# Dynamic convolution, linear attention, FP8 feed-forward and Fourier layers over image quads

A Trainium2 kernel in raw Bass, and a series of changes to it. Each change is traced through the code, then its result is given.

Each trip of the `q` loop takes four images, transposes them into `T` as 96 channel rows by 3136 tokens, and passes them through two mixed-weight convolutions, attention, two FP8 feed-forward layers and a Fourier block, with a layer norm ahead of the last four. The PE writes matmuls and transposes into the eight PSUM banks of `P`; ACT and the Vector engine empty them, gpsimd writes padding and constant rows, and the sync engine moves the images in and out. Outside the convolutions and the Fourier block, work goes by chunks of 448 tokens, and banks and half buffers alternate by chunk index. Each hand-over is a `Signal`, whose `at(q, n)` gives `q * self.per + n`, so wherever `at` is used `per` must equal the increments of one trip. Buffers such as `H1`, `YT` and `Hf` are written again on every trip, so the signals also hold a new writer behind earlier readers.

## The inputs

The reference program's inputs, by name, type and shape:

~~~text
x: float32 [32, 56, 56, 24]
L0_conv_Wr: float32 [24, 4]
L0_conv_br: float32 [4]
L0_conv_Wpw: float32 [4, 24, 96]
L0_conv_bpw: float32 [4, 96]
L0_conv_Wdw: float32 [4, 3, 3, 96]
L0_conv_bdw: float32 [4, 96]
L0_conv_Wpwl: float32 [4, 96, 24]
L0_conv_bpwl: float32 [4, 24]
L0_conv_g1: float32 [96]
L0_conv_b1: float32 [96]
L0_conv_m1: float32 [96]
L0_conv_v1: float32 [96]
L0_conv_g2: float32 [96]
L0_conv_b2: float32 [96]
L0_conv_m2: float32 [96]
L0_conv_v2: float32 [96]
L0_conv_g3: float32 [24]
L0_conv_b3: float32 [24]
L0_conv_m3: float32 [24]
L0_conv_v3: float32 [24]
L1_conv_Wr: float32 [24, 4]
L1_conv_br: float32 [4]
L1_conv_Wpw: float32 [4, 24, 96]
L1_conv_bpw: float32 [4, 96]
L1_conv_Wdw: float32 [4, 3, 3, 96]
L1_conv_bdw: float32 [4, 96]
L1_conv_Wpwl: float32 [4, 96, 24]
L1_conv_bpwl: float32 [4, 24]
L1_conv_g1: float32 [96]
L1_conv_b1: float32 [96]
L1_conv_m1: float32 [96]
L1_conv_v1: float32 [96]
L1_conv_g2: float32 [96]
L1_conv_b2: float32 [96]
L1_conv_m2: float32 [96]
L1_conv_v2: float32 [96]
L1_conv_g3: float32 [24]
L1_conv_b3: float32 [24]
L1_conv_m3: float32 [24]
L1_conv_v3: float32 [24]
L2_attn_Wqkv: float32 [24, 72]
L2_attn_bqkv: float32 [72]
L2_attn_Wff: float32 [24, 24]
L2_attn_bff: float32 [24]
L2_ffn_W1: float32 [96, 24]
L2_ffn_b1: float32 [96]
L2_ffn_W2: float32 [24, 96]
L2_ffn_b2: float32 [24]
L3_attn_w1: float32 [48, 24]
L3_attn_bn1_gamma: float32 [48]
L3_attn_bn1_beta: float32 [48]
L3_attn_bn1_mean: float32 [48]
L3_attn_bn1_var: float32 [48]
L3_attn_r: float32 [48, 48]
L3_attn_i: float32 [48, 48]
L3_attn_rb: float32 [48]
L3_attn_ib: float32 [48]
L3_attn_w2: float32 [24, 48]
L3_attn_bn2_gamma: float32 [24]
L3_attn_bn2_beta: float32 [24]
L3_attn_bn2_mean: float32 [24]
L3_attn_bn2_var: float32 [24]
L3_ffn_W1: float32 [96, 24]
L3_ffn_b1: float32 [96]
L3_ffn_W2: float32 [24, 96]
L3_ffn_b2: float32 [24]
~~~

## The kernel

This version passes the check below. Parts that the changes do not touch are left out, as marked.

~~~python
from contextlib import ExitStack
import concourse.bass as bass
from concourse import mybir
import numpy as np
F32 = mybir.dt.float32
F16 = mybir.dt.float16
F8 = mybir.dt.float8e5
ALU = mybir.AluOpType
ACT = mybir.ActivationFunctionType
AX = mybir.AxisListType
HW = 56
TOK = HW * HW
CH = 24
QI = 4
R = QI * CH
HID = 96
NT = QI * HID // 128
E = 4
CK = 448
NCK = TOK // CK
BLK = 112
NB = TOK // BLK
BPG = CK // BLK
SR = 14
NS = HW // SR
PITCH = 64
PADW = HW + 2
LB = 14
LN_N = TOK // LB
FH = 48
K1 = HW // 2 + 1
HDIM = 4
PE_TAPS = (0, 1, 2)
VE_TAPS = tuple(t for t in range(9) if t not in PE_TAPS)
NTAP = 9
DCOL = NTAP + 2 + CH
PACKS = {
# ... lines 38 to 51 left out
def size(shape):
    return int(np.prod(shape))
class Signal:
    def __init__(self, sem, per_quad):
        self.sem, self.per = sem, per_quad
    def at(self, q, n):
        return q * self.per + n
def build(nc, x, packs, out):
    NQ = x.shape[0] // QI
    x_v = x.rearrange("b h w c -> b (h w c)").rearrange("b (p f) -> b p f", p=BLK)
    out_v = out.rearrange("b h w c -> b (h w c)").rearrange("b (p f) -> b p f", p=BLK)
    BF = NB * CH
    with ExitStack() as ctx:
        def sb(name, shape, dt=F32):
            return ctx.enter_context(nc.sbuf_tensor(name, list(shape), dt))
        def sig(name, per_quad):
            return Signal(ctx.enter_context(nc.semaphore(name)), per_quad)
# ... lines 69 to 94 left out
        T = sb("T", [R, TOK])
        D = sb("D", [128, TOK])
        SQ = sb("SQ", [R, TOK])
        Y = sb("Y", [R + 1, 64 * HW])
# ... lines 99 to 130 left out
        YT = arena[0:BLK, reg1:reg1 + NB * (R + 1)].rearrange("p (b n) -> p b n", b=NB)
# ... lines 132 to 135 left out
        UV = arena[0:R, 0:58 * 112].rearrange("p (s n) -> p s n", s=58)
        WT = arena[0:2 * K1, 0:HW * R].rearrange("p (x n) -> p x n", x=HW)
# ... lines 138 to 143 left out
        S2 = D[0:2 * HW, 0:K1 * R].rearrange("p (k n) -> p k n", k=K1)
        P = ctx.enter_context(nc.psum_tensor("P", [128, 8, 512], F32))
        def rows2(p0, p1, bank):
            return P[p0:p1, bank:bank + 2, :].rearrange("p b (r w) -> p (b r) w", w=PITCH)[:, 0:SR, 0:HW]
        par_loaded = {k: sig(f"par_{k}_loaded", 0) for k in PACKS}
        xin_loaded = sig("xin_loaded", 16 * QI)
        out_stored = sig("out_stored", 16)
        consts_set = sig("consts_set", 0)
        setup_act = sig("setup_act", 0)
        setup_vec = sig("setup_vec", 0)
        pads_zero = sig("pads_zero", 1)
        fpads_zero = sig("fpads_zero", 1)
        in_tp = sig("in_transposed", NCK)
        in_evac = sig("in_evacuated", NCK)
        chain_v = sig("vector_chain", 0)
        pw_ready = sig("pooled_weights_ready", 2)
        lg_psum = sig("logits_in_psum", 2)
        lg_ready = sig("logits_ready", 2)
        rw_ready = sig("routing_ready", 2)
        cw_ready = sig("conv_weights_ready", 2)
        NU = NS * NT
        h1_psum = sig("h1_in_psum", 2 * NU)
        h1_ready = sig("h1_ready", 2 * NU)
        dw_psum = sig("dw_in_psum", 2 * NU)
        dw_taken = sig("dw_taken", 2 * NU)
        acc_ready = sig("acc_ready", 2 * NU)
        h2_ready = sig("h2_ready", 2 * NU)
        cv_psum = sig("conv_out_in_psum", 2 * NS)
        cv_added = sig("conv_out_added", 2 * NS)
        cen_psum = sig("centred_in_psum", 4 * NCK)
        d_ready = sig("centred_ready", 4 * NCK)
        sq_ready = sig("squares_ready", 4 * NCK)
        var_psum = sig("variance_in_psum", 4)
        sd_ready = sig("deviation_ready", 4)
        rs_ready = sig("rstd_ready", 4)
        rs_psum = sig("rstd_in_psum", 4 * NCK)
        y_ready = sig("normalised_ready", 4 * NCK)
        yt_psum = sig("yt_in_psum", NCK)
        yt_ready = sig("yt_ready", NCK)
        gram_psum = sig("gram_in_psum", 1)
        att_v = sig("attention_vector_step", 5)
        att_p = sig("attention_tensor_step", 4)
        at_psum = sig("attention_in_psum", NCK)
        at_added = sig("attention_added", NCK)
        f1_psum = sig("ffn_hidden_in_psum", 2 * NCK)
        f1_half = sig("ffn_hidden_half", 2 * NCK)
        f1_bias = sig("ffn_hidden_biased", 2 * NCK)
        f1_ready = sig("ffn_hidden_ready", 2 * NCK)
        f2_psum = sig("ffn_out_in_psum", 2 * NCK)
        f2_half = sig("ffn_out_half", 2 * NCK)
        f2_bias = sig("ffn_out_biased", 2 * NCK)
        f2_added = sig("ffn_added", 2 * NCK)
        NX, NA, NSG, NW, NBI, NTR, NFO = 14, 12, 8, 6, 8, 12, 7
        hf_psum = sig("fourier_hidden_in_psum", NX)
# ... lines 198 to 204 left out
        sp_relu = sig("spectrum_rectified", NSG)
        uv_ready = sig("folded_spectrum_ready", NSG)
        s2_psum = sig("projected_in_psum", NW)
        s2_ready = sig("projected_ready", NW)
        wf_psum = sig("second_idft_in_psum", NBI)
        wf_act = sig("second_idft_by_act", NBI // 2)
        wf_vec = sig("second_idft_by_vec", NBI // 2)
        wt_psum = sig("turned_in_psum", NTR)
        wt_act = sig("turned_by_act", NTR // 2)
        wt_vec = sig("turned_by_vec", NTR // 2)
        fo_psum = sig("fourier_out_in_psum", NFO)
        fo_added = sig("fourier_added", NFO)
        ot_psum = sig("out_in_psum", NCK)
        ot_act = sig("out_by_act", 4)
        ot_vec = sig("out_by_vec", 3)
        waits_passed = sig("waits_passed", 0)
        def stand(eng):
            eng.sem_inc(waits_passed.sem)
        def hold(eng, signal, value):
            eng.wait_ge(signal.sem, value)
            stand(eng)
        tok_j = T[:, :].rearrange("c (p j) -> c j p", j=NB)
        T_xy = T[:, :].rearrange("c (y x) -> c x y", x=HW)
        Y_x = Y[:, :].rearrange("c (y x) -> c x y", x=HW)
        block = ctx.enter_context(nc.Block())
        @block.sync
        def _(sp):
            def load(q):
                for i in range(QI):
                    sp.dma_start(xin[:, :, CH * i:CH * (i + 1)],
                                 x_v[bass.ds(q * QI + i, 1), :, :].rearrange("b p (j c) -> (b p) j c", c=CH)
                                 ).then_inc(xin_loaded.sem, 16)
            sp.dma_start(pack_t["a"][:, :], packs["a"]).then_inc(par_loaded["a"].sem, 16)
            load(0)
            sp.dma_start(pack_t["b"][:, :], packs["b"]).then_inc(par_loaded["b"].sem, 16)
            def store(q):
                sp.wait_ge(ot_act.sem, ot_act.at(q, 4))
                sp.wait_ge(ot_vec.sem, ot_vec.at(q, 3))
                sp.dma_start(out_v[bass.ds(q * QI, QI), :, :].rearrange("b p f -> p b f"), xout[:, :, :]).then_inc(out_stored.sem, 16)
            if NQ > 1:
                with sp.Fori(0, NQ - 1) as q:
                    sp.wait_ge(in_tp.sem, in_tp.at(q, NCK))
                    load(q + 1)
                    store(q)
            store(NQ - 1)
            sp.wait_ge(out_stored.sem, 16 * (NQ + 1))
        @block.gpsimd
        def _(pool_e):
            pool_e.sem_inc(out_stored.sem, 16)
            for n, (dst, value) in enumerate(((Y[0:R, TOK:], 0.0), (Y[R:R + 1, :], 1.0), (eps[:, 0:1], 1e-5), (eps[:, 1:2], 1e-3))):
                pool_e.memset(dst, value).then_inc(consts_set.sem, 1)
                pool_e.wait_ge(consts_set.sem, n + 1)
            with pool_e.Fori(0, NQ) as q:
                hold(pool_e, in_evac, in_evac.at(q, NCK))
                for j in range(NT):
                    pool_e.memset(H1[:, j, 0:PADW:PADW - 1, :], 0.0)
                    last = pool_e.memset(H1[:, j, 1:1 + HW, 0:PADW:PADW - 1], 0.0)
                last.then_inc(pads_zero.sem, 1)
                hold(pool_e, cv_added, cv_added.at(q, 2 * NS))
                pool_e.memset(YT[:, :, R:R + 1], 1.0).then_inc(pads_zero.sem, 1)
                hold(pool_e, f2_added, f2_added.at(q, NCK))
                pool_e.memset(Hf[:, :, HW:64], 0.0).then_inc(fpads_zero.sem, 1)
        pads_zero.per = 2
        @block.tensor
        def _(pe):
            def input_transposes(q):
                pe.wait_ge(xin_loaded.sem, xin_loaded.at(q, 16 * QI))
                for g in range(NCK):
                    if g >= 4:
                        pe.wait_ge(in_evac.sem, in_evac.at(q, g - 3))
                    for s in range(BPG):
                        j = BPG * g + s
                        last = pe.transpose(P[0:R, g % 4, BLK * s:BLK * (s + 1)],
                                            xin[:, j, :], par["ident"][0:BLK, 0:BLK])
                    last.then_inc(in_tp.sem, 1)
            def router(q, L):
                pe.wait_ge(pw_ready.sem, pw_ready.at(q, L + 1))
                for n in range(1 + NT):
                    last = pe.matmul(P[:, 6, E * n:E * (n + 1)], par["sel"][0:R, 128 * n:128 * (n + 1)],
                                     pw[:, :], start=True, stop=True)
                last.then_inc(lg_psum.sem, 1)
            def conv(q, L):
                U0 = L * NU
                def pw1(s, j):
                    u = NT * s + j
                    if u >= 2:
                        pe.wait_ge(h1_ready.sem, h1_ready.at(q, U0 + u - 1))
                    for h, (r0, n) in enumerate(((0, 8), (8, 6))):
                        t0 = (SR * s + r0) * HW
                        last = pe.matmul(P[:, 2 * (u % 2) + h, 0:n * PITCH].rearrange("p (r w) -> p r w", w=PITCH)[:, :, 0:HW],
# ... lines 295 to 310 left out
                def pw2(s):
                    pe.wait_ge(h2_ready.sem, h2_ready.at(q, U0 + NT * (s + 1)))
                    if s >= 1:
                        pe.wait_ge(cv_added.sem, cv_added.at(q, L * NS + s))
                    for j in range(NT):
                        for h, (r0, n) in enumerate(((0, 8), (8, 6))):
# ... lines 317 to 331 left out
            def layer_norm(q, n):
                N0 = n * NCK
                for c in range(NCK):
                    if c >= 4:
                        pe.wait_ge(d_ready.sem, d_ready.at(q, N0 + c - 3))
                    pe.matmul(P[0:R, c % 4, 0:CK], par["cen"][0:R, :], T[:, CK * c:CK * (c + 1)],
                              start=True, stop=True).then_inc(cen_psum.sem, 1)
                for b in range(LB):
                    if b % 2 == 0:
                        pe.wait_ge(sq_ready.sem, sq_ready.at(q, N0 + b // 2 + 1))
                    last = pe.matmul(P[0:LB * QI, 4, 0:LN_N], par["selv"][0:R, b, :],
                                     SQ[:, LN_N * b:LN_N * (b + 1)], start=(b == 0), stop=(b == LB - 1))
                last.then_inc(var_psum.sem, 1)
                pe.wait_ge(rs_ready.sem, rs_ready.at(q, n + 1))
                for c in range(NCK):
                    if c >= 4:
                        pe.wait_ge(y_ready.sem, y_ready.at(q, N0 + c - 3))
                    for h in range(2):
                        last = pe.matmul(P[0:R, c % 4, LN_N * h:LN_N * (h + 1)],
                                         par["selb"][0:LB * QI, 2 * c + h, :], rstd[:, :], start=True, stop=True)
                    last.then_inc(rs_psum.sem, 1)
            def attention(q):
                def gram(g):
                    pe.wait_ge(yt_ready.sem, yt_ready.at(q, g + 1))
                    for b in range(BPG * g, BPG * (g + 1)):
                        last = pe.matmul(P[0:R + 1, 6, 0:R + 1], YT[:, b, :], YT[:, b, :],
                                         start=(b == 0), stop=(b == NB - 1))
                    return last
                pe.wait_ge(pads_zero.sem, pads_zero.at(q, 2))
                for g in range(NCK):
                    pe.wait_ge(y_ready.sem, y_ready.at(q, g + 1))
                    if g >= 2:
                        pe.wait_ge(yt_ready.sem, yt_ready.at(q, g - 1))
                    for s in range(BPG):
                        b = BPG * g + s
                        last = pe.transpose(P[0:BLK, 4 + g % 2, R * s:R * (s + 1)],
                                            Y[0:R, BLK * b:BLK * (b + 1)], par["ident"][0:R, 0:R])
                    last.then_inc(yt_psum.sem, 1)
                    if g >= 1:
                        gram(g - 1)
                gram(NCK - 1).then_inc(gram_psum.sem, 1)
                pe.wait_ge(att_v.sem, att_v.at(q, 1))
                pe.matmul(P[0:R, 7, 0:CH], Gm[:, 0:R], par["wva"][0:R + 1, :], start=True, stop=True)
                pe.matmul(P[0:R, 7, 32:32 + CH], par["s97"][0:R + 1, :], att[:, 0, 0:CH],
                          start=True, stop=True).then_inc(att_p.sem, 1)
                pe.wait_ge(att_v.sem, att_v.at(q, 2))
                pe.matmul(P[0:R, 7, 64:64 + CH], par["wkbd"][0:R, :], att[0:R, 1, 0:CH],
                          start=True, stop=True).then_inc(att_p.sem, 1)
                pe.wait_ge(att_v.sem, att_v.at(q, 3))
                pe.matmul(P[0:R, 7, 96:96 + CH + 1], bd[:, 0, :], par["wqt"][0:R, :],
                          start=True, stop=True).then_inc(att_p.sem, 1)
                pe.wait_ge(att_v.sem, att_v.at(q, 4))
                pe.matmul(P[0:R, 7, 128:128 + CH], bd[:, 1, :], par["wff"][0:R, :], start=True, stop=True)
                pe.matmul(P[0:R, 7, 160:161], par["wffbd"][0:R, :], att[0:R, 4, CH:CH + 1],
                          start=True, stop=True).then_inc(att_p.sem, 1)
                pe.wait_ge(att_v.sem, att_v.at(q, 5))
                for c in range(NCK):
                    if c >= 4:
                        pe.wait_ge(at_added.sem, at_added.at(q, c - 3))
                    pe.matmul(P[0:R, c % 4, 0:CK], bd[:, 2, :], Y[0:R, CK * c:CK * (c + 1)],
                              start=True, stop=True).then_inc(at_psum.sem, 1)
            def ffn(q, L):
                C0 = L * NCK
                def second(c):
                    pe.wait_ge(f1_ready.sem, f1_ready.at(q, C0 + c + 1))
                    if c >= 2:
                        pe.wait_ge(f2_half.sem, f2_half.at(q, C0 + c - 1))
                    stand(pe)
                    for j in range(NT):
                        last = pe.matmul(P[0:R, 6 + c % 2, 0:CK], w2q[L][:, j, :],
                                         h8[:, c % 2, CK * j:CK * (j + 1)], start=(j == 0), stop=(j == NT - 1))
                    last.then_inc(f2_psum.sem, 1)
                for c in range(NCK):
                    pe.wait_ge(y_ready.sem, y_ready.at(q, (1 + 2 * L) * NCK + c + 1))
                    if c == 0:
                        pe.wait_ge(y_ready.sem, y_ready.at(q, (2 + 2 * L) * NCK))
                    if c >= 2:
                        pe.wait_ge(f1_half.sem, f1_half.at(q, C0 + c - 1))
                    stand(pe)
                    for j in range(NT):
                        last = pe.matmul(P[:, 3 * (c % 2) + j, 0:CK], w1q[L][:, 128 * j:128 * (j + 1)],
                                         y8[:, CK * c:CK * (c + 1)], start=True, stop=True)
                    last.then_inc(f1_psum.sem, 1)
                    if c >= 1:
                        second(c - 1)
                second(NCK - 1)
            def fourier(q):
                pe.wait_ge(y_ready.sem, y_ready.at(q, 3 * NCK))
                for g in range(NX):
                    if g >= 4:
                        pe.wait_ge(hf_ready.sem, hf_ready.at(q, g - 3))
# ... lines 423 to 430 left out
                for g in range(NA):
# ... lines 432 to 435 left out
                    for s in range(8):
                        for ri, m in enumerate(("dr", "di")):
                            last = pe.matmul(P[64 * ri:64 * (ri + 1), 4 + g % 4, 2 * K1 * s:2 * K1 * (s + 1)],
                                             Hf[:, 8 * g + s, :], par[m][:, :], start=True, stop=True)
# ... lines 440 to 450 left out
                for g in range(NW):
                    k_end = min(5 * g + 5, K1)
                    pe.wait_ge(uv_ready.sem, uv_ready.at(q, (2 * k_end - 1) // 8 + 1))
                    if g >= 4:
                        pe.wait_ge(s2_ready.sem, s2_ready.at(q, g - 3))
# ... lines 456 to 468 left out
                    for k in range(4 * g, k_end):
                        o = 2 * HW * (k % 4)
                        last = pe.matmul(P[0:R, g % 4, o:o + 2 * HW], S2[:, k, :], par["g"][0:2 * HW, k, :],
                                         start=True, stop=True)
                    last.then_inc(wf_psum.sem, 1)
                pe.wait_ge(wf_act.sem, wf_act.at(q, NBI // 2))
                pe.wait_ge(wf_vec.sem, wf_vec.at(q, NBI // 2))
                for g in range(NTR):
                    if g >= 4:
                        pe.wait_ge(wt_act.sem, wt_act.at(q, (g - 4) // 2 + 1))
                        if g >= 5:
                            pe.wait_ge(wt_vec.sem, wt_vec.at(q, (g - 5) // 2 + 1))
                    stand(pe)
                    for xx in range(5 * g, min(5 * g + 5, HW)):
                        o = R * (xx % 5)
                        last = pe.transpose(P[0:2 * K1, 4 + g % 4, o:o + R], Wf[:, xx, :], par["ident"][0:R, 0:R])
                    last.then_inc(wt_psum.sem, 1)
                pe.wait_ge(wt_act.sem, wt_act.at(q, NTR // 2))
                pe.wait_ge(wt_vec.sem, wt_vec.at(q, NTR // 2))
                for g in range(NFO):
                    if g >= 4:
                        pe.wait_ge(fo_added.sem, fo_added.at(q, g - 3))
                    for s in range(8):
                        last = pe.matmul(P[0:R, g % 4, HW * s:HW * (s + 1)], WT[:, 8 * g + s, :],
                                         par["ir"][0:2 * K1, :], start=True, stop=True)
                    last.then_inc(fo_psum.sem, 1)
            def output_transposes(q):
# ... lines 496 to 505 left out
                pe.wait_ge(ot_vec.sem, ot_vec.at(q, 3))
            pe.wait_ge(par_loaded["a"].sem, 16)
            pe.wait_ge(par_loaded["b"].sem, 16)
            pe.wait_ge(consts_set.sem, 4)
            pe.wait_ge(setup_vec.sem, 1)
            with pe.Fori(0, NQ) as q:
                input_transposes(q)
                for L in range(2):
                    router(q, L)
                    conv(q, L)
                pe.wait_ge(cv_added.sem, cv_added.at(q, 2 * NS))
                layer_norm(q, 0)
                attention(q)
                pe.wait_ge(at_added.sem, at_added.at(q, NCK))
                layer_norm(q, 1)
                ffn(q, 0)
                pe.wait_ge(f2_added.sem, f2_added.at(q, NCK))
                layer_norm(q, 2)
                fourier(q)
                pe.wait_ge(fo_added.sem, fo_added.at(q, NFO))
                layer_norm(q, 3)
                ffn(q, 1)
                pe.wait_ge(f2_added.sem, f2_added.at(q, 2 * NCK))
                output_transposes(q)
        @block.scalar
        def _(act):
            def setup():
                act.wait_ge(par_loaded["a"].sem, 16)
                act.wait_ge(par_loaded["b"].sem, 16)
                act.wait_ge(consts_set.sem, 4)
                for L in range(2):
                    act.activation(tiny[:, 16 * L:16 * L + 6].rearrange("p (a b) -> p a b", a=NT),
                                   par[f"bn{L}"][:, :, :, 3], ACT.Sqrt, bias=eps[:, 1:2]).then_inc(setup_act.sem, 1)
                    act.activation(tiny[0:R, 16 * L + 6:16 * L + 7], par[f"bn3{L}"][0:R, 3:4], ACT.Sqrt,
                                   bias=eps[0:R, 1:2]).then_inc(setup_act.sem, 1)
                    act.activation(tiny[:, 32 + CH * L:32 + CH * (L + 1)], par[f"bn3f{L}"][:, 1, :], ACT.Sqrt,
                                   bias=eps[:, 1:2]).then_inc(setup_act.sem, 1)
                act.activation(tiny[0:R, 80:81], par["fbn2"][0:R, 3:4], ACT.Sqrt, bias=eps[0:R, 0:1]).then_inc(setup_act.sem, 1)
                act.activation(tiny[0:R, 96:96 + 2 * CH], par["fbn2f"][0:R, 1, :], ACT.Sqrt,
                               bias=eps[0:R, 0:1]).then_inc(setup_act.sem, 1)
                act.activation(par["fbn1"][0:R + 1, 3, :], par["fbn1"][0:R + 1, 3, :], ACT.Sqrt,
                               bias=eps[0:R + 1, 0:1]).then_inc(setup_act.sem, 1)
            def copy_in(q):
                for g in range(NCK):
                    act.wait_ge(in_tp.sem, in_tp.at(q, g + 1))
                    act.activation(tok_j[:, BPG * g:BPG * (g + 1), :], P[0:R, g % 4, 0:CK].rearrange("p (s n) -> p s n", s=BPG),
                                   ACT.Copy, accum_out=part[:, g:g + 1]).then_inc(in_evac.sem, 1)
            def conv(q, L):
                U0 = L * NU
                act.wait_ge(lg_ready.sem, lg_ready.at(q, L + 1))
                act.activation(rw[:, :], rw[:, :], ACT.Sigmoid).then_inc(rw_ready.sem, 1)
                act.wait_ge(cw_ready.sem, cw_ready.at(q, L + 1))
                if L == 0:
                    act.wait_ge(pads_zero.sem, pads_zero.at(q, 1))
                def relu1(s, j):
                    u = NT * s + j
                    act.wait_ge(h1_psum.sem, h1_psum.at(q, U0 + u + 1))
                    act.activation(H1[:, j, 1 + SR * s:1 + SR * (s + 1), 1:1 + HW], rows2(0, 128, 2 * (u % 2)),
                                   ACT.Relu, bias=biasA[:, j, 1:2], scale=bns[L][:, j, 1:2]).then_inc(h1_ready.sem, 1)
                def relu2(u):
                    s, j = u // NT, u % NT
                    act.wait_ge(acc_ready.sem, acc_ready.at(q, U0 + u + 1))
                    if s >= 2:
                        act.wait_ge(cv_psum.sem, cv_psum.at(q, L * NS + s - 1))
                    act.activation(h2[:, s % 2, j, :], acc[:, u % 2, :], ACT.Relu, bias=biasA[:, j, 0:1],
                                   scale=bns[L][:, j, 0:1]).then_inc(h2_ready.sem, 1)
                for j in range(NT):
                    relu1(0, j)
                for s in range(NS):
                    for j in range(NT):
                        if s + 1 < NS:
                            relu1(s + 1, j)
                        u = NT * s + j
                        if u >= 1:
                            relu2(u - 1)
                relu2(NU - 1)
            def layer_norm(q, n):
                for c in range(NCK):
                    act.wait_ge(d_ready.sem, d_ready.at(q, n * NCK + c + 1))
                    act.activation(SQ[:, CK * c:CK * (c + 1)], D[0:R, CK * c:CK * (c + 1)], ACT.Square).then_inc(sq_ready.sem, 1)
                act.wait_ge(var_psum.sem, var_psum.at(q, n + 1))
                act.activation(sdev[:, :], P[0:LB * QI, 4, 0:LN_N], ACT.Sqrt, bias=eps[0:LB * QI, 0:1]).then_inc(sd_ready.sem, 1)
            def attention(q):
                act.wait_ge(pads_zero.sem, pads_zero.at(q, 2))
                for g in range(NCK):
                    act.wait_ge(yt_psum.sem, yt_psum.at(q, g + 1))
                    act.activation(YT[:, BPG * g:BPG * (g + 1), 0:R], P[0:BLK, 4 + g % 2, 0:BPG * R].rearrange("p (s n) -> p s n", s=BPG),
                                   ACT.Copy).then_inc(yt_ready.sem, 1)
            def ffn(q, L):
                C0 = L * NCK
                def out_half(c):
                    act.wait_ge(f2_psum.sem, f2_psum.at(q, C0 + c + 1))
                    if c >= 2:
                        act.wait_ge(f2_bias.sem, f2_bias.at(q, C0 + c - 1))
                    act.activation(o16[:, 0, c % 2, :], P[0:R, 6 + c % 2, 0:CK], ACT.Copy).then_inc(f2_half.sem, 1)
                for c in range(NCK):
                    act.wait_ge(f1_psum.sem, f1_psum.at(q, C0 + c + 1))
                    if c >= 2:
                        act.wait_ge(f1_bias.sem, f1_bias.at(q, C0 + c - 1))
                    act.activation(f16a[:, c % 2, :].rearrange("p (j n) -> p j n", j=NT),
                                   P[:, 3 * (c % 2):3 * (c % 2) + NT, 0:CK], ACT.Copy).then_inc(f1_half.sem, 1)
                    if c >= 1:
                        out_half(c - 1)
                out_half(NCK - 1)
# ... lines 610 to 673 left out
        def _(ve):
            links = [0]
            def link(ins, q=None):
                links[0] += 1
                ins.then_inc(chain_v.sem, 1)
                ve.wait_ge(chain_v.sem, links[0] if q is None else q * LINKS + links[0])
            def setup():
                ve.wait_ge(par_loaded["a"].sem, 16)
                ve.wait_ge(par_loaded["b"].sem, 16)
                for L in range(2):
                    ve.tensor_copy(w1q[L][:, :], par[f"w1{L}"][0:R, :], saturate=False)
# ... lines 685 to 725 left out
            def router(q, L):
                if L == 0:
                    ve.wait_ge(in_evac.sem, in_evac.at(q, NCK))
                link(ve.tensor_reduce(pool[:, :], part[:, 0:(NCK if L == 0 else NS)], AX.X, ALU.add), q)
                ve.tensor_scalar(pw[:, :], par[f"wr{L}"][0:R, :], pool[:, :], 1.0 / TOK, ALU.mult, ALU.mult).then_inc(pw_ready.sem, 1)
                ve.wait_ge(lg_psum.sem, lg_psum.at(q, L + 1))
                ve.tensor_tensor(rw[:, :], P[:, 6, 0:16], par[f"br{L}"][:, :], ALU.add).then_inc(lg_ready.sem, 1)
                ve.wait_ge(rw_ready.sem, rw_ready.at(q, L + 1))
                ve.tensor_tensor(mixd[:, :, :, :], par[f"wd{L}"][:, :, :, :],
                                 rw[:, E:16].rearrange("p (j e) -> p j e", j=NT).unsqueeze(2).broadcast_to([128, NT, DCOL, E]), ALU.mult)
                link(ve.tensor_tensor(mixk[:, :, :], par[f"wkx{L}"][0:R, :, :],
                                      rw[0:R, 0:E].unsqueeze(1).broadcast_to([R, HID + 1, E]), ALU.mult), q)
                ve.tensor_reduce(Dm[:, :, :].rearrange("p j t -> p (j t)"), mixd[:, :, :, :].rearrange("p j t e -> p (j t) e"), AX.X, ALU.add)
                link(ve.tensor_reduce(Wks[:, :], mixk[:, :, :], AX.X, ALU.add), q)
                ve.tensor_tensor(Wk1[:, :].rearrange("p (i m) -> p i m", i=QI), Wks[:, 0:HID].unsqueeze(1).broadcast_to([R, QI, HID]),
                                 par["maskI"][0:R, :].unsqueeze(2).broadcast_to([R, QI, HID]), ALU.mult)
                ve.tensor_tensor(Wk2[:, :, :].rearrange("p j (i f) -> p j i f", i=QI),
                                 Dm[:, :, NTAP + 2:].unsqueeze(2).broadcast_to([128, NT, QI, CH]),
                                 ms3[L][:, :, :].rearrange("p j (i f) -> p j i f", i=QI), ALU.mult)
                for j in range(NT):
                    for k, tap in enumerate(PE_TAPS):
                        ve.tensor_scalar(diag[:, j, k, :], par["ident"][:, :], Dm[:, j, tap:tap + 1], None, ALU.mult)
                ve.tensor_scalar(bias3[:, :], Wks[:, HID:HID + 1], bn3s[L][:, 0:1], bn3s[L][:, 1:2], ALU.mult, ALU.add)
                link(ve.tensor_tensor(biasA[:, :, :], Dm[:, :, NTAP:NTAP + 2], bns[L][:, :, :], ALU.mult), q)
                ve.tensor_tensor(biasA[:, :, :], biasA[:, :, :], bnc[L][:, :, :], ALU.add).then_inc(cw_ready.sem, 1)
            def conv(q, L):
                U0 = L * NU
                def taps(s, j):
                    u = NT * s + j
                    a = acc[:, u % 2, :].rearrange("p (r w) -> p r w", w=HW)
                    ve.wait_ge(dw_psum.sem, dw_psum.at(q, U0 + u + 1))
                    ve.wait_ge(h1_ready.sem, h1_ready.at(q, U0 + NT * min(s + 1, NS - 1) + j + 1))
                    if u >= 2:
                        ve.wait_ge(h2_ready.sem, h2_ready.at(q, U0 + u - 1))
                    for k, tap in enumerate(VE_TAPS):
                        r, c = SR * s + tap // 3, tap % 3
                        ins = ve.scalar_tensor_tensor(a, H1[:, j, r:r + SR, c:c + HW], Dm[:, j, tap:tap + 1],
                                                      rows2(0, 128, 4) if k == 0 else a, ALU.mult, ALU.add)
                        if k == 0:
                            ins.then_inc(dw_taken.sem, 1)
                            ve.wait_ge(dw_taken.sem, dw_taken.at(q, U0 + u + 1))
                        elif k < len(VE_TAPS) - 1:
                            link(ins, q)
                        else:
                            ins.then_inc(acc_ready.sem, 1)
                def add(s):
                    t = T[:, SR * s * HW:SR * (s + 1) * HW].rearrange("p (r w) -> p r w", w=HW)
                    ve.wait_ge(cv_psum.sem, cv_psum.at(q, L * NS + s + 1))
                    ve.scalar_tensor_tensor(t, rows2(0, R, 6), bias3[:, :], t, ALU.add, ALU.add,
                                            accum_out=part[:, s:s + 1]).then_inc(cv_added.sem, 1)
                for s in range(NS):
                    for j in range(NT):
                        taps(s, j)
                    if s >= 1:
                        add(s - 1)
                add(NS - 1)
                ve.wait_ge(cv_added.sem, cv_added.at(q, (L + 1) * NS))
            def layer_norm(q, n, fp8):
                N0 = n * NCK
                for c in range(NCK):
                    ve.wait_ge(cen_psum.sem, cen_psum.at(q, N0 + c + 1))
                    ve.tensor_copy(D[0:R, CK * c:CK * (c + 1)], P[0:R, c % 4, 0:CK]).then_inc(d_ready.sem, 1)
                ve.wait_ge(sd_ready.sem, sd_ready.at(q, n + 1))
                ve.reciprocal(rstd[:, :], sdev[:, :]).then_inc(rs_ready.sem, 1)
                for c in range(NCK):
                    ve.wait_ge(rs_psum.sem, rs_psum.at(q, N0 + c + 1))
                    if fp8:
                        stand(ve)
                    dst = y8 if fp8 else Y
                    ve.tensor_tensor(dst[0:R, CK * c:CK * (c + 1)], D[0:R, CK * c:CK * (c + 1)], P[0:R, c % 4, 0:CK],
                                     ALU.mult, saturate=False).then_inc(y_ready.sem, 1)
            def attention(q):
                def to_blocks(n, src):
                    return ve.tensor_tensor(bd[:, n, :].rearrange("p (i c) -> p i c", i=QI), src.unsqueeze(1).broadcast_to([R, QI, CH]),
                                            par["maskI"][0:R, :].unsqueeze(2).broadcast_to([R, QI, CH]), ALU.mult)
                ve.wait_ge(gram_psum.sem, gram_psum.at(q, 1))
                link(ve.tensor_tensor(Gm[:, :], P[0:R + 1, 6, 0:R + 1], par["m97"][0:R + 1, :], ALU.mult), q)
                ve.tensor_scalar(att[:, 0, 0:CH], par["wva"][0:R + 1, :], Gm[:, R:R + 1], None, ALU.mult).then_inc(att_v.sem, 1)
                ve.wait_ge(att_p.sem, att_p.at(q, 1))
                ve.tensor_copy(att[0:R, 2, 0:CH], P[0:R, 7, 32:32 + CH])
                ve.tensor_copy(att[0:R, 1, 0:CH], P[0:R, 7, 0:CH]).then_inc(att_v.sem, 1)
                ve.wait_ge(att_p.sem, att_p.at(q, 2))
                ve.wait_ge(att_v.sem, att_v.at(q, 2))
                link(ve.scalar_tensor_tensor(att[0:R, 3, 0:CH], att[0:R, 2, 0:CH], par["bk"][0:R, :], P[0:R, 7, 64:64 + CH], ALU.mult, ALU.add), q)
                link(ve.tensor_tensor(att[0:R, 3, 0:CH], att[0:R, 3, 0:CH], par["hmask"][0:R, :], ALU.mult), q)
                to_blocks(0, att[0:R, 3, 0:CH]).then_inc(att_v.sem, 1)
                ve.wait_ge(att_p.sem, att_p.at(q, 3))
                link(ve.tensor_copy(att[0:R, 4, 0:CH + 1], P[0:R, 7, 96:96 + CH + 1]), q)
                to_blocks(1, att[0:R, 4, 0:CH]).then_inc(att_v.sem, 1)
                ve.wait_ge(att_p.sem, att_p.at(q, 4))
                ve.tensor_tensor(cA[:, :], P[0:R, 7, 160:161], par["bff"][0:R, :], ALU.add)
                to_blocks(2, P[0:R, 7, 128:128 + CH]).then_inc(att_v.sem, 1)
                ve.wait_ge(att_v.sem, att_v.at(q, 5))
                for c in range(NCK):
                    t = T[:, CK * c:CK * (c + 1)]
                    ve.wait_ge(at_psum.sem, at_psum.at(q, c + 1))
                    ve.scalar_tensor_tensor(t, P[0:R, c % 4, 0:CK], cA[:, :], t, ALU.add, ALU.add).then_inc(at_added.sem, 1)
            def ffn(q, L):
                C0 = L * NCK
                def out_add(c):
                    ve.wait_ge(f2_half.sem, f2_half.at(q, C0 + c + 1))
                    ve.tensor_scalar(o16[:, 1, c % 2, :], o16[:, 0, c % 2, :], qb[L][0:R, NT:NT + 1], None, ALU.add).then_inc(f2_bias.sem, 1)
                    ve.wait_ge(f2_bias.sem, f2_bias.at(q, C0 + c + 1))
                    t = T[:, CK * c:CK * (c + 1)]
                    ve.tensor_tensor(t, t, o16[:, 1, c % 2, :], ALU.add).then_inc(f2_added.sem, 1)
                for c in range(NCK):
                    ve.wait_ge(f1_half.sem, f1_half.at(q, C0 + c + 1))
                    for j in range(NT):
                        last = ve.tensor_scalar(f16b[:, c % 2, CK * j:CK * (j + 1)], f16a[:, c % 2, CK * j:CK * (j + 1)],
                                                qb[L][:, j:j + 1], 0.0, ALU.add, ALU.max)
                    last.then_inc(f1_bias.sem, 1)
                    ve.wait_ge(f1_bias.sem, f1_bias.at(q, C0 + c + 1))
                    if c >= 2:
                        ve.wait_ge(f2_psum.sem, f2_psum.at(q, C0 + c - 1))
                    stand(ve)
                    ve.tensor_copy(h8[:, c % 2, :], f16b[:, c % 2, :], saturate=False).then_inc(f1_ready.sem, 1)
                    if c >= 1:
                        out_add(c - 1)
                out_add(NCK - 1)
            def fourier(q):
                for g in range(1, NA, 2):
                    ve.wait_ge(ya_psum.sem, ya_psum.at(q, g + 1))
                    ve.tensor_copy(Y2[:, :, :, 8 * g:8 * g + 8].rearrange("p k j c -> p c j k"),
                                   P[:, 4 + g % 4, 0:16 * K1].rearrange("p (c j k) -> p c j k", c=8, j=2)).then_inc(ya_vec.sem, 1)
                def fold(g):
                    n = min(8, 2 * K1 - 8 * g)
                    ve.wait_ge(sp_relu.sem, sp_relu.at(q, g + 1))
                    ins = []
                    for k, op in ((0, ALU.add), (1, ALU.subtract)):
                        ins.append(ve.scalar_tensor_tensor(UV[:, 8 * g:8 * g + n, HW * k:HW * (k + 1)],
                                                           m24[g % 2][:, k, 0:n * HW].rearrange("p (s w) -> p s w", w=HW), 0.0,
                                                           m13[:, g % 2, k, 0:n * HW].rearrange("p (s w) -> p s w", w=HW), ALU.max, op))
                    ins[-1].then_inc(uv_ready.sem, 1)
                for g in range(NSG):
                    n = min(8, 2 * K1 - 8 * g)
                    ve.wait_ge(sp_act.sem, sp_act.at(q, g + 1))
                    if g >= 2:
                        ve.wait_ge(uv_ready.sem, uv_ready.at(q, g - 1))
                    xi = P[0:R, 2 * (g % 2):2 * (g % 2) + 2, :].rearrange("p b (s w) -> p (b s) w", w=128)[:, 0:n, HW:2 * HW]
                    rd, idg = par["fri"][0:R, 0:1], par["fri"][0:R, 1:2]
                    for dst, k, sc in ((m13[:, g % 2, 0], 0, fneg[:, 1:2]), (m24[g % 2][:, 0], 0, idg),
                                       (m13[:, g % 2, 1], 1, rd), (m24[g % 2][:, 1], 1, fneg[:, 0:1])):
                        last = ve.scalar_tensor_tensor(dst[:, 0:n * HW].rearrange("p (s w) -> p s w", w=HW), xi, sc,
                                                       pp[:, g % 2, k, 0:n * HW].rearrange("p (s w) -> p s w", w=HW), ALU.mult, ALU.add)
                    last.then_inc(sp_sum.sem, 1)
                    if g >= 1:
                        fold(g - 1)
                fold(NSG - 1)
                for g in range(1, NBI, 2):
                    n = min(4, K1 - 4 * g)
# ... lines 876 to 887 left out
            def copy_out(q):
                ve.wait_ge(out_stored.sem, out_stored.at(q, 16))
                for g in range(1, NCK, 2):
                    ve.wait_ge(ot_psum.sem, ot_psum.at(q, g + 1))
                    ve.tensor_copy(xout[:, :, :].rearrange("p i (j c) -> p j i c", c=CH)[:, BPG * g:BPG * (g + 1), :, :],
                                   P[0:BLK, g % 4, 0:BPG * R].rearrange("p (s i c) -> p s i c", s=BPG, i=QI)).then_inc(ot_vec.sem, 1)
            setup()
            LINKS = 2 * (4 + NU * (len(VE_TAPS) - 2)) + 4
            before = links[0]
            with ve.Fori(0, NQ) as q:
                for L in range(2):
                    router(q, L)
                    conv(q, L)
                layer_norm(q, 0, False)
                attention(q)
                layer_norm(q, 1, True)
                ffn(q, 0)
                layer_norm(q, 2, False)
                fourier(q)
                layer_norm(q, 3, True)
                ffn(q, 1)
                copy_out(q)
            assert links[0] - before == LINKS, (links[0] - before, LINKS)
def _shape_constants():
    row_i, row_c = np.arange(R) // CH, np.arange(R) % CH
    hid_i = np.arange(NT * 128) // HID
    same = (row_i[:, None] == row_i[None, :]).astype(np.float32)
    c = {"ident": np.eye(128), "maskI": (row_i[:, None] == np.arange(QI)[None, :])}
    c["sel"] = np.concatenate([same, np.zeros((R, 128 - R)), row_i[:, None] == hid_i[None, :]], axis=1)
    m2 = hid_i[:, None] == row_i[None, :]
# ... lines 918 to 951 left out
def _parameters(a):
# ... lines 953 to 955 left out
    def tiles(v):
        return v.reshape(NT, 128, *v.shape[1:]).swapaxes(0, 1)
# ... lines 958 to 962 left out
    for L in range(2):
# ... lines 964 to 966 left out
        p[f"br{L}"] = np.tile(g["br"], (128, 4))
# ... lines 968 to 975 left out
        p[f"bn3f{L}"] = np.tile(np.stack([g["g3"], g["v3"]])[None], (128, 1, 1))
# ... lines 977 to 994 left out
    p["fbn1"] = np.tile(np.stack([np.tile(m["bn1_" + k], QI) for k in ("gamma", "beta", "mean", "var")])[None], (R + 1, 1, 1))
    p["fri"] = np.tile(np.stack([np.diagonal(m["r"]), np.diagonal(m["i"]), m["rb"], m["ib"]], axis=1), (2, 1))
    p["fw2"] = blocks(m["w2"].T, 2)
    p["fbn2f"] = np.tile(np.stack([np.tile(m["bn2_gamma"], 2), np.tile(m["bn2_var"], 2)])[None], (R, 1, 1))
# ... lines 999 to 1007 left out
def kernel(**inputs):
# ... lines 1009 to 1016 left out
    for key, items in PACKS.items():
        arrays[f"in_pack_{key}"] = _pack(items, vals)
        packs[key] = nc.dram_tensor(f"in_pack_{key}", arrays[f"in_pack_{key}"].shape, F32, kind="ExternalInput").ap()
    x_ap = nc.dram_tensor("in_x", x.shape, F32, kind="ExternalInput").ap()
    out_ap = nc.dram_tensor("out_y", x.shape, F32, kind="ExternalOutput").ap()
# ... lines 1022 to 1025 left out
~~~

## The check

Each version is built for the chip and then run in the instruction-level simulator with its race detector on. The run must end, and the outputs must be finite and agree with the reference within bounds. A version can fail by a data race (a PSUM bank conflict among them), a semaphore race, a deadlock, NaN or inf, wrong values, a read of memory that it has not written, or a refusal by the build. The simulator fills memory that was never written with NaN and refuses most reads of bytes that still belong to an earlier tile.

## Change 1, to the kernel above

~~~diff
--- before.py
+++ after.py
@@ -217,9 +217,8 @@
         ot_psum = sig("out_in_psum", NCK)
         ot_act = sig("out_by_act", 4)
         ot_vec = sig("out_by_vec", 3)
-        waits_passed = sig("waits_passed", 0)
         def stand(eng):
-            eng.sem_inc(waits_passed.sem)
+            eng.wait_ge(par_loaded["a"].sem, 16)
         def hold(eng, signal, value):
             eng.wait_ge(signal.sem, value)
             stand(eng)
@@ -396,7 +395,6 @@
                     pe.wait_ge(f1_ready.sem, f1_ready.at(q, C0 + c + 1))
                     if c >= 2:
                         pe.wait_ge(f2_half.sem, f2_half.at(q, C0 + c - 1))
-                    stand(pe)
                     for j in range(NT):
                         last = pe.matmul(P[0:R, 6 + c % 2, 0:CK], w2q[L][:, j, :],
                                          h8[:, c % 2, CK * j:CK * (j + 1)], start=(j == 0), stop=(j == NT - 1))
@@ -407,7 +405,6 @@
                         pe.wait_ge(y_ready.sem, y_ready.at(q, (2 + 2 * L) * NCK))
                     if c >= 2:
                         pe.wait_ge(f1_half.sem, f1_half.at(q, C0 + c - 1))
-                    stand(pe)
                     for j in range(NT):
                         last = pe.matmul(P[:, 3 * (c % 2) + j, 0:CK], w1q[L][:, 128 * j:128 * (j + 1)],
                                          y8[:, CK * c:CK * (c + 1)], start=True, stop=True)
@@ -478,7 +475,6 @@
                         pe.wait_ge(wt_act.sem, wt_act.at(q, (g - 4) // 2 + 1))
                         if g >= 5:
                             pe.wait_ge(wt_vec.sem, wt_vec.at(q, (g - 5) // 2 + 1))
-                    stand(pe)
                     for xx in range(5 * g, min(5 * g + 5, HW)):
                         o = R * (xx % 5)
                         last = pe.transpose(P[0:2 * K1, 4 + g % 4, o:o + R], Wf[:, xx, :], par["ident"][0:R, 0:R])
~~~

The change makes `stand` wait on `par_loaded["a"]` instead of incrementing `waits_passed`, drops that semaphore, and removes three `stand(pe)` calls in `ffn` and `fourier`. Two things are to be checked: whether each PE matmul or transpose there starts only after every wait written above it, and whether the gpsimd memsets behind `hold` stay ordered after `in_evac`, `cv_added` and `f2_added`.

`second(c)` has `wait_ge` on `f1_ready` for C0 + c + 1 and, from c = 2, on `f2_half` for C0 + c - 1, both in the PE's stream ahead of its three matmuls. They cover chunk c of `h8` and the copies of chunks 0 to c - 2 out of the `P` banks. The chunk loop does the same with `y_ready` and `f1_half`, and the `Wf` transposes stand behind the `wt_act` and `wt_vec` counts. The dropped `stand(pe)` only added 1 to `waits_passed`: it named no buffer and made the PE wait for nothing. Each matmul and transpose still starts behind every wait above it.

`hold` keeps `eng.wait_ge(signal.sem, value)` as its first line. The values stay 7q + 7 for `in_evac`, 8q + 8 for `cv_added` and 14q + 7 for `f2_added`, so the three groups of memsets follow the same work. The added wait asks for 16 on `par_loaded["a"]`. The sync engine's first DMA adds those 16 with no wait before it, and every `then_inc` in this kernel only raises a count, so this wait opens once and stays open.

Verdict: it passes the check.

Result: the version passed the check.

## Change 2, on top of change 1

~~~diff
--- before.py
+++ after.py
@@ -153,6 +153,8 @@
         setup_vec = sig("setup_vec", 0)
         pads_zero = sig("pads_zero", 1)
         fpads_zero = sig("fpads_zero", 1)
+        conv_idle = sig("conv_idle", 1)
+        att_idle = sig("att_idle", 1)
         in_tp = sig("in_transposed", NCK)
         in_evac = sig("in_evacuated", NCK)
         chain_v = sig("vector_chain", 0)
@@ -182,7 +184,7 @@
         yt_ready = sig("yt_ready", NCK)
         gram_psum = sig("gram_in_psum", 1)
         att_v = sig("attention_vector_step", 5)
-        att_p = sig("attention_tensor_step", 4)
+        att_p = sig("attention_tensor_step", 5)
         at_psum = sig("attention_in_psum", NCK)
         at_added = sig("attention_added", NCK)
         f1_psum = sig("ffn_hidden_in_psum", 2 * NCK)
@@ -395,6 +397,7 @@
                     pe.wait_ge(f1_ready.sem, f1_ready.at(q, C0 + c + 1))
                     if c >= 2:
                         pe.wait_ge(f2_half.sem, f2_half.at(q, C0 + c - 1))
+                    stand(pe)
                     for j in range(NT):
                         last = pe.matmul(P[0:R, 6 + c % 2, 0:CK], w2q[L][:, j, :],
                                          h8[:, c % 2, CK * j:CK * (j + 1)], start=(j == 0), stop=(j == NT - 1))
@@ -405,6 +408,7 @@
                         pe.wait_ge(y_ready.sem, y_ready.at(q, (2 + 2 * L) * NCK))
                     if c >= 2:
                         pe.wait_ge(f1_half.sem, f1_half.at(q, C0 + c - 1))
+                    stand(pe)
                     for j in range(NT):
                         last = pe.matmul(P[:, 3 * (c % 2) + j, 0:CK], w1q[L][:, 128 * j:128 * (j + 1)],
                                          y8[:, CK * c:CK * (c + 1)], start=True, stop=True)
@@ -475,6 +479,7 @@
                         pe.wait_ge(wt_act.sem, wt_act.at(q, (g - 4) // 2 + 1))
                         if g >= 5:
                             pe.wait_ge(wt_vec.sem, wt_vec.at(q, (g - 5) // 2 + 1))
+                    stand(pe)
                     for xx in range(5 * g, min(5 * g + 5, HW)):
                         o = R * (xx % 5)
                         last = pe.transpose(P[0:2 * K1, 4 + g % 4, o:o + R], Wf[:, xx, :], par["ident"][0:R, 0:R])
~~~

The change declares `conv_idle` and `att_idle`, sets the per-quad count of `att_p` to 5, and puts back three `stand(pe)` calls, which wait on `par_loaded["a"]`. Two things are to be checked: whether `att_p` rises per quad by the count that `att_p.at` assumes, and whether the restored `stand(pe)` waits are always satisfied when the PE reaches them.

The PE's `attention` carries four `then_inc(att_p.sem, 1)`: on the `s97`, `wkbd`, `wqt` and `wffbd` matmuls. `att_p.at(q, n)` is now 5q + n. In quad 0 the Vector engine asks for 1 to 4 and gets them; the quad ends with `att_p` at 4 and `att_v` at 5.

In quad 1 the Vector engine's `wva` product raises `att_v` to 6, and the engine then waits for `att_p.at(1, 1)`, which is 6. The PE passes `att_v.at(1, 1)`, also 6, and its `s97` matmul brings `att_p` to 5. The PE next waits for `att_v.at(1, 2)`, which is 7. The seventh `att_v` sits on the copy into `att[0:R, 1, 0:CH]`, behind the Vector engine's wait. The sixth `att_p` sits on the `wkbd` matmul, behind the PE's wait. Each engine needs the other's next step.

The restored `stand(pe)` asks for 16 on `par_loaded["a"]`, a count the PE has already passed before its loop, so those waits are open. The circle at `att_p` stops both engines for good.

Verdict: it deadlocks.

Result: the version deadlocked.

~~~text
DeadlockException: Deadlock detected!
simulate(): machine quiescent with 12 timeline(s) still parked — deadlock:
  Core 0: PE waits for DVE, DVE waits for PE.
  The program has branches, so an instruction said to be still to come may never run.
  Core 0: PE is stuck at I-786 (Matmult, kernel.py:379): attention_vector_step (Sem138) is 6 and must be >= 7. DVE I-3411 (TensorScalarPtr, kernel.py:804) adds 1 on each pass of its loop, and DVE is stuck in that loop at I-3417; 4 more instructions would add to it.
  Core 0: DVE is stuck at I-3417 (TensorCopy, kernel.py:806): attention_tensor_step (Sem139) is 5 and must be >= 6. PE I-782 (Matmult, kernel.py:376) adds 1 on each pass of its loop, and PE is stuck in that loop at I-786; 3 more instructions would add to it.
[cut]
~~~

## Change 3, on top of change 1

~~~diff
--- before.py
+++ after.py
@@ -153,6 +153,8 @@
         setup_vec = sig("setup_vec", 0)
         pads_zero = sig("pads_zero", 1)
         fpads_zero = sig("fpads_zero", 1)
+        conv_idle = sig("conv_idle", 1)
+        att_idle = sig("att_idle", 1)
         in_tp = sig("in_transposed", NCK)
         in_evac = sig("in_evacuated", NCK)
         chain_v = sig("vector_chain", 0)
@@ -217,8 +219,9 @@
         ot_psum = sig("out_in_psum", NCK)
         ot_act = sig("out_by_act", 4)
         ot_vec = sig("out_by_vec", 3)
+        waits_passed = sig("waits_passed", 0)
         def stand(eng):
-            eng.wait_ge(par_loaded["a"].sem, 16)
+            eng.sem_inc(waits_passed.sem)
         def hold(eng, signal, value):
             eng.wait_ge(signal.sem, value)
             stand(eng)
@@ -254,14 +257,14 @@
                 pool_e.memset(dst, value).then_inc(consts_set.sem, 1)
                 pool_e.wait_ge(consts_set.sem, n + 1)
             with pool_e.Fori(0, NQ) as q:
-                hold(pool_e, in_evac, in_evac.at(q, NCK))
+                pool_e.wait_ge(in_evac.sem, in_evac.at(q, NCK))
                 for j in range(NT):
                     pool_e.memset(H1[:, j, 0:PADW:PADW - 1, :], 0.0)
-                    last = pool_e.memset(H1[:, j, 1:1 + HW, 0:PADW:PADW - 1], 0.0)
+                    last = pool_e.memset(H1[:, j, :, 0:PADW:PADW - 1], 0.0)
                 last.then_inc(pads_zero.sem, 1)
-                hold(pool_e, cv_added, cv_added.at(q, 2 * NS))
+                pool_e.wait_ge(conv_idle.sem, conv_idle.at(q, 1))
                 pool_e.memset(YT[:, :, R:R + 1], 1.0).then_inc(pads_zero.sem, 1)
-                hold(pool_e, f2_added, f2_added.at(q, NCK))
+                pool_e.wait_ge(att_idle.sem, att_idle.at(q, 1))
                 pool_e.memset(Hf[:, :, HW:64], 0.0).then_inc(fpads_zero.sem, 1)
         pads_zero.per = 2
         @block.tensor
@@ -833,7 +836,6 @@
                     ve.wait_ge(f1_bias.sem, f1_bias.at(q, C0 + c + 1))
                     if c >= 2:
                         ve.wait_ge(f2_psum.sem, f2_psum.at(q, C0 + c - 1))
-                    stand(ve)
                     ve.tensor_copy(h8[:, c % 2, :], f16b[:, c % 2, :], saturate=False).then_inc(f1_ready.sem, 1)
                     if c >= 1:
                         out_add(c - 1)
~~~

The change makes `stand` increment `waits_passed`, moves two gpsimd waits to new semaphores `conv_idle` and `att_idle`, extends the `H1` column memset to all rows, and drops one `stand(ve)`. Two things are to be checked: whether the two `H1` memsets may write the same corner elements without a wait between them, and whether `conv_idle` and `att_idle` reach the values gpsimd waits for.

`PADW` is 58, so the first memset of each j writes rows 0 and 57 of `H1` over all 58 columns. The second now writes columns 0 and 57 over rows 0 to 57, where it had rows 1 to 56. Both name the elements (0, 0), (0, 57), (57, 0) and (57, 57) on 128 partitions. The first memset carries no increment and no wait stands between the two, so gpsimd issues the second without proof that the first has completed. The race detector meets a write to the corners behind an unfinished write. Both write 0.0, so the corners would hold 0.0 in either order, but the check fails a version for such a race all the same.

The diff holds a second fault. It introduces `conv_idle` and `att_idle` and uses them only in waits: in quad 0 gpsimd asks for 1 against 0 and would stand before the `YT` memset, leaving the PE and ACT at `pads_zero.at(q, 2)`. The `H1` memsets come earlier in gpsimd's stream than that wait, so the overlapping writes are met first.

Verdict: it fails with a data race.

Result: the version failed with a data race.

~~~text
RaceCondition: Single-core race (core 0)
WRITE(arena) without proper synchronization with prior op WRITE(arena) which is Pool instruction #9, but this WRITE is only synchronized with Pool instructions through #8.
Prior Instruction I-140 :  PL Memset wait:S[in_evacuated]>=R[Pool_tmp_137] out=[dt.float32@arena_set:[[14796, 128], [3306, 2], [1, 58]]] mode=Const constant=0 
Current Instruction I-141 :  PL Memset out=[dt.float32@arena_set:[[14796, 128], [58, 58], [57, 2]]] mode=Const constant=0 
~~~
